# A change to a kernel

A Trainium2 kernel in raw Bass. Each change is traced through the code before it is run; then its result is given, and at the end why.

## The inputs

The reference program's inputs, by name, type and shape:

~~~text
x: float32 [16, 112, 256]
ctx_1024: float32 [16, 375, 256]
mask_Bx1xSxS2_ff1: float32 [16, 1, 112, 375]
g_xattn: float32 [2]
g_ffn: float32 [2]
L0_xattn_Wq: float32 [256, 1024]
L0_xattn_Wk: float32 [256, 1024]
L0_xattn_Wv: float32 [256, 1024]
L0_xattn_Wo: float32 [1024, 256]
L0_xattn_bo: float32 [256]
L0_ffn_w_gate: float32 [768, 256]
L0_ffn_w_up: float32 [768, 256]
L0_ffn_w_down: float32 [256, 768]
L1_xattn_wq_w: float32 [256, 256]
L1_xattn_wq_b: float32 [256]
L1_xattn_wk_w: float32 [256, 256]
L1_xattn_wk_b: float32 [256]
L1_xattn_wv_w: float32 [256, 256]
L1_xattn_wv_b: float32 [256]
L1_xattn_wo_w: float32 [256, 256]
L1_xattn_wo_b: float32 [256]
L1_ffn_norm_weight: float32 [256]
L1_ffn_router_w: float32 [8, 256]
L1_ffn_sw1: float32 [256, 1024]
L1_ffn_sb1: float32 [1024]
L1_ffn_sw2: float32 [1024, 256]
L1_ffn_sb2: float32 [256]
L1_ffn_ew1: float32 [8, 256, 1024]
L1_ffn_eb1: float32 [8, 1024]
L1_ffn_ew2: float32 [8, 1024, 256]
L1_ffn_eb2: float32 [8, 256]
~~~

## The kernel

This version passes the check below. Parts that the changes do not touch are left out, as marked.

~~~python
import concourse.bass as bass
from concourse import mybir
from contextlib import ExitStack
F32 = mybir.dt.float32
F16 = mybir.dt.float16
U32 = mybir.dt.uint32
I32 = mybir.dt.int32
ALU = mybir.AluOpType
ACT = mybir.ActivationFunctionType
AX = mybir.AxisListType
B, S, D, NC = 16, 112, 256, 375
T = B * S
KD = D // 128
NKV, KV = 3, 125
# ... lines 15 to 19 left out
OC0 = FF0 // 128
FF1 = 1024
# ... lines 22 to 33 stand in the diff
GW = TG * S
NP = H // 2
WS = 32.0
MAGIC = 12582912.0
QMAX = 32767.0
UQ = 65536.0
def wait(eng, sem, n):
    if not (isinstance(n, int) and n <= 0):
        eng.wait_ge(sem, n)
class Chain:
    def __init__(self, eng, sem):
        self.eng, self.sem, self.n = eng, sem, 0
# ... lines 46 to 49 left out
def make_allocators(nc, ctx):
    def sb(name, shape, dt=F32):
        return ctx.enter_context(nc.sbuf_tensor(name, shape, dt))
    def ps(name, shape, dt=F32):
        return ctx.enter_context(nc.psum_tensor(name, shape, dt))
    def sem(name):
        return ctx.enter_context(nc.semaphore(name))
# ... lines 57 to 65 left out
        sb, ps, sem = make_allocators(nc, ctx)
# ... lines 67 to 81 left out
def norm_phase(nc, tag, x_res, ident32, xh, xl, n_out=None, rms_w=None, quant=None, weights=((), 0), start=None,
               quantiser=None):
    with ExitStack() as ctx:
        sb, ps, sem = make_allocators(nc, ctx)
# ... lines 86 to 91 left out
        tmp = sb(f"{tag}_tmp", [S, B])
# ... lines 93 to 99 left out
        scaled, w_hi, w_lo, rms_in, tanh_done = (sem(f"{tag}_{n}") for n in (
            "scaled", "w_hi", "w_lo", "rms_in", "tanh_done"))
        chain, var_ready, std_ready = sem(f"{tag}_chain"), sem(f"{tag}_var_ready"), sem(f"{tag}_std_ready")
# ... lines 103 to 240 left out
def attention0_phase(nc, A, x_res, xh, xl, ident32, tanh_g, ctx16, start):
    SC = float(DH0) ** -0.5 / (WS * WS)
    PW = 384
    with ExitStack() as ctx:
        sb, ps, sem = make_allocators(nc, ctx)
# ... lines 246 to 256 left out
        gate = sb("a0_gate", [S, 1])
# ... lines 258 to 543 left out
        sb, ps, sem = make_allocators(nc, ctx)
# ... lines 545 to 552 left out
        gate = sb("f0_gate", [S, 1])
# ... lines 554 to 712 left out
class WeightQuantiser:
    NAMES = ("L0_ffn_w_up", "L0_ffn_w_gate", "L0_ffn_w_down")
    def __init__(self, nc, A, wup, wgt, wdn, ident32):
        self.nc, self.A, self.out, self.ident32 = nc, A, (wup, wgt, wdn), ident32
# ... lines 717 to 726 left out
         self.lo_done) = (sem(f"qw_{n}") for n in ("chain", "scales", "divided", "rounded", "whole", "ready",
                                                   "transposed", "hi_done", "lo_done"))
# ... lines 729 to 749 left out
        link = Chain(dve, self.chain)
# ... lines 751 to 779 left out
    def transpose(self, pe):
        for n, (m, k, c0, srcs) in enumerate(self.groups):
            pe.wait_ge(self.ready, m + 1)
            wait(pe, self.lo_done, n - 3)
            for i, s in enumerate(srcs):
                mm = self.nc.tensor.transpose(self.tp[:, n % 4, i * 128:(i + 1) * 128], self.q[:, s:s + 128],
# ... lines 786 to 793 left out
    def low(self, dve):
        for n, (m, k, c0, srcs) in enumerate(self.groups):
            w = 128 * len(srcs)
            dve.wait_ge(self.hi_done, n + 1)
# ... lines 798 to 804 stand in the diff
    HD = HG * DH1
    VW = DH1 + 1
    PW = 384
    with ExitStack() as ctx:
        sb, ps, sem = make_allocators(nc, ctx)
# ... lines 810 to 815 left out
        bias = sb("a1_bias", [128, 3, KD])
        bias_q = sb("a1_bias_q", [128, 2, KD])
        bo, bo_g = sb("a1_bo", [S, D]), sb("a1_bo_g", [S, D])
        gate = sb("a1_gate", [S, 1])
# ... lines 820 to 829 left out
        pt = sb("a1_pt", [KV, 2, 2, 2, NKV, 128], F16)
        nb = sb("a1_nb", [S, 2, 2])
# ... lines 832 to 838 stand in the diff
        ps_o = ps("a1_ps_o", [128, 512])
# ... lines 840 to 849 stand in the diff
        JOBS = [("K0", 1), ("K1", 1), ("OT", -1), ("W", -1), ("Q", 1), ("V0", 1), ("V1", 1), None]
# ... lines 851 to 863 left out
        def heads(p):
            base = 8 * (p // 4) + 4 * (p % 4 // 2) + p % 2
# ... lines 866 to 868 left out
        def _(sp):
            def load(b):
                if b >= 2:
                    sp.wait_ge(job_done, NUMBER["V1", b - 2] + 1)
                sp.dma_start(cx[:, b % 2, :, :, :].rearrange("p a k n -> p (a k n)"), ctx16[b]
                             ).then_inc(ctx_in[b % 2], 16)
                wait(sp, masked, NP * (b - 1))
                sp.dma_start(maskt[:, b % 2, :], A["mask"][b]).then_inc(mask_in[b % 2], 16)
# ... lines 877 to 885 stand in the diff
            for b in range(1, B):
# ... lines 887 to 1039 left out
                    probabilities_low(g - 1)
        @block.gpsimd
# ... lines 1042 to 1048 stand in the diff
            pool.wait_ge(own_made, 1)
            for r in range(4):
# ... lines 1051 to 1053 left out
            pool.wait_ge(bo_scaled, 1)
            for b in range(B):
                nc.gpsimd.tensor_tensor(x_res[:, b, :], x_res[:, b, :], bo_g[:], ALU.add).then_inc(bo_added, 1)
        @block.vector
        def _(dve):
# ... lines 1059 to 1120 left out
            nc.vector.tensor_scalar(bo_g[:], bo[:], tanh_g[0:S, 1:2], None, ALU.mult).then_inc(bo_scaled, 1)
# ... lines 1122 to 1125 left out
            for g in range(SLOTS):
                if g < G:
                    maxima(g)
                for name, b in slot_job(g):
# ... lines 1130 to 1149 stand in the diff
        idxf = sb("m_idxf", [S, B, 2])
        num_e, num_t = sb("m_num_e", [128, E]), sb("m_num_t", [128, MAXT])
# ... lines 1152 to 1191 stand in the diff
        block = ctx.enter_context(nc.Block())
        def source(c):
            return (E if c < 4 else c // 4 - 1), c % 4
        def place(part, c):
# ... lines 1196 to 1204 left out
        def scale_of(c):
            e, q = source(c)
            return nws[:, q:q + 1] if q < KD else WS
        @block.sync
# ... lines 1209 to 1233 stand in the diff
            nc.gpsimd.memset(before[:], 1.0).then_inc(numbered, 1)
            pool.wait_ge(numbered, 1)
            nc.gpsimd.affine_select(out=before[:], in_=before[:], compare_op=ALU.is_gt, fill=0.0, base=0,
                                    pattern=[[1, 128]], channel_multiplier=-1).then_inc(consts, 1)
            nc.gpsimd.memset(ones[:], 1.0).then_inc(consts, 1)
            nc.gpsimd.iota(num_e[:], pattern=[[1, E]], base=0, channel_multiplier=0,
                           allow_small_or_imprecise_dtypes=True).then_inc(consts, 1)
            nc.gpsimd.iota(num_t[:], pattern=[[1, MAXT]], base=0, channel_multiplier=0,
# ... lines 1242 to 1258 stand in the diff
                if g < 2:
                    pe.wait_ge(normed, TG * (g + 1))
                else:
                    pe.wait_ge(normed_act, TG * (g - 1))
                for k in range(KD):
                    j = g * KD + k
                    wait(pe, x_lo, j - 3)
                    for i in range(TG):
                        mm = nc.tensor.transpose(p2[:, j % 4, i * S:(i + 1) * S],
                                                 norm[:, g * TG + i, k * 128:(k + 1) * 128], ident32[0:S, 0:S])
                    mm.then_inc(x_transposed, 1)
            def route():
                pe.wait_ge(rw_ready, 1)
                pe.wait_ge(x_lo, NG * KD)
                for t in range(B):
                    tt, c = slice(t * S, (t + 1) * S), t * 2 * E
                    wide = [rw[:, k].rearrange("p a e -> p (a e)") for k in range(KD)]
                    nc.tensor.matmul(px[0:S, 0, c:c + 2 * E], xh[:, 0, tt], wide[0], start=True, stop=False)
                    for k in range(KD):
                        nc.tensor.matmul(px[0:S, 0, c:c + E], xl[:, k, tt], rw[:, k, 0, :], start=False, stop=False)
# ... lines 1279 to 1285 stand in the diff
                                          both[:].rearrange("p t e -> p (t e)"), start=True, stop=True)
                mm.then_inc(ranked, 1)
            def move_weights():
                pe.wait_ge(wts_ready, 1)
                pe.wait_ge(chain, COUNTED)
                for g in range(NG):
                    wait(pe, wt_lo, g - 1)
                    for i in range(TG):
# ... lines 1294 to 1299 stand in the diff
                if n == 0:
                    pe.wait_ge(w_lo, KD)
                wait(pe, relu_done, n - 1)
                jj = slice(j * 128, (j + 1) * 128)
                products(nc, p1[:, n % 2, 0:GW], [
                    (w1[0][k][:, SHARED, jj], w1[1][k][:, SHARED, jj], xh[:, k, g * GW:(g + 1) * GW],
                     xl[:, k, g * GW:(g + 1) * GW]) for k in range(KD)]).then_inc(up_done, 1)
            def second(n):
# ... lines 1308 to 1317 left out
                for i in range(TG):
                    ii, r = slice(i * S, (i + 1) * S), n % RING
                    for part, (a, b) in enumerate(((hh, 0), (hh, 1), (hl, 0))):
                        mm = nc.tensor.matmul(p2[0:S, i, 0:D], a[:, r, ii], w2[:, SHARED, j, b, :],
                                              start=(j == 0 and part == 0), stop=False)
                    if j == HC1 - 1:
                        for part, (a, b) in enumerate(((0, 0), (0, 1), (1, 0))):
                            mm = nc.tensor.matmul(p2[0:S, i, 0:D], wT[:, a, g * TG + i, :], b2[:, b], start=False,
# ... lines 1326 to 1332 left out
            for n in range(LAG, STEPS + LAG):
                if n < STEPS:
                    up(n)
                second(n - LAG)
                if n == RANK_AT:
# ... lines 1338 to 1343 stand in the diff
                act.wait_ge(arrived[c % LB], 16 * (c // LB + 1))
                if c >= NW - 4 + KD:
                    act.wait_ge(down_done, STEPS)
                elif c >= NW - 4:
                    act.wait_ge(up_done, STEPS)
                nc.scalar.activation(place(0, c), staged(c), ACT.Copy, scale=scale_of(c)).then_inc(w_hi, 1)
# ... lines 1350 to 1354 left out
            def hidden(n):
# ... lines 1356 to 1358 left out
                nc.scalar.activation(h32[:, n % 2, :], p1[:, n % 2, 0:GW], ACT.Relu, bias=b1[:, E, j:j + 1],
                                     scale=1.0 / WS).then_inc(relu_done, 1)
# ... lines 1361 to 1363 left out
            act.wait_ge(small_in, NSMALL)
            nc.scalar.activation(nws[:], nw[:], ACT.Copy, scale=WS).then_inc(nw_ready, 1)
            act.wait_ge(nw_ready, 1)
            for k in range(KD):
                nc.scalar.activation(rw[:, k, 0, :], rw32[:, k, :], ACT.Copy, scale=nws[:, k:k + 1]).then_inc(rw_hi, 1)
            split(0)
            act.wait_ge(var_ready, 1)
            nc.scalar.activation(small[:, 1, :], small[:, 0, :], ACT.Sqrt).then_inc(std_ready, 1)
# ... lines 1372 to 1378 stand in the diff
                nc.scalar.activation(norm[:, t, 0:D], norm[:, t, 0:D], ACT.Identity, bias=small[:, 7, t:t + 1],
                                     scale=small[:, 6, t:t + 1]).then_inc(normed_act, 1)
# ... lines 1381 to 1388 left out
            nc.scalar.activation(prob[:], lg[:], ACT.Exp, scale=-1.0 / WS).then_inc(exp_done, 1)
            hidden(2)
            split(3)
            for n in range(3, STEPS):
                hidden(n)
# ... lines 1394 to 1400 stand in the diff
                                             px[0:E, g % 2, 0:GW], ACT.Copy).then_inc(wt_hi, 1)
            for c in range(STEPS - 3, NW):
                split(c)
        @block.vector
        def _(dve):
            def split(c):
                dve.wait_ge(w_hi, c + 1)
                nc.vector.scalar_tensor_tensor(out=place(1, c), in0=staged(c), scalar=scale_of(c), in1=place(0, c),
                                               op0=ALU.mult, op1=ALU.subtract).then_inc(w_lo, 1)
            def low_x(g):
                for k in range(KD):
                    j = g * KD + k
                    dve.wait_ge(x_hi, j + 1)
                    nc.vector.tensor_tensor(xl[:, k, g * GW:(g + 1) * GW], p2[:, j % 4, 0:GW],
                                            xh[:, k, g * GW:(g + 1) * GW], ALU.subtract).then_inc(x_lo, 1)
            def low(n):
                dve.wait_ge(h_hi, n + 1)
# ... lines 1418 to 1428 stand in the diff
                    nc.vector.tensor_tensor(wT[0:E, 1, g * TG:(g + 1) * TG, :].rearrange("p t s -> p (t s)"),
                                            px[0:E, g % 2, 0:GW],
                                            wT[0:E, 0, g * TG:(g + 1) * TG, :].rearrange("p t s -> p (t s)"),
                                            ALU.subtract).then_inc(wt_lo, 1)
            stat = Chain(dve, stat_chain)
            link = Chain(dve, chain)
            bias = Chain(dve, bias_chain)
            var, std, rstd, var2, std2, r2, scale, shift = (small[:, i, :] for i in range(8))
# ... lines 1437 to 1458 left out
            reciprocal_root(var, std, rstd, 1)
            stat(nc.vector.tensor_tensor(tmp[:, :, 1], rstd, rstd, ALU.mult))
# ... lines 1461 to 1467 stand in the diff
            stat(nc.vector.tensor_tensor(scale, rstd, r2, ALU.mult))
            nc.vector.scalar_tensor_tensor(out=shift, in0=mv[:, :, 0], scalar=-1.0, in1=scale, op0=ALU.mult,
                                           op1=ALU.mult).then_inc(scale_ready, 1)
            dve.wait_ge(kept, 16 * B)
            for t in range(HALF):
                nc.vector.tensor_scalar(norm[:, t, 0:D], norm[:, t, 0:D], mv[:, t, 0:1], small[:, 6, t:t + 1],
                                        ALU.subtract, ALU.mult).then_inc(normed, 1)
# ... lines 1475 to 1496 left out
            for t in range(B):
                last = nc.vector.max_index(idx[:, t, :], top[:, t, :], prob[:, t, :])
# ... lines 1499 to 1505 stand in the diff
            link(nc.vector.tensor_tensor(den[:], top[:, :, 0], top[:, :, 1], ALU.add))
            nc.vector.tensor_tensor(both[:], hot[:, 0], hot[:, 1], ALU.add).then_inc(both_ready, 1)
            link(nc.vector.tensor_scalar(den[:], den[:], 1e-6, None, ALU.add))
# ... lines 1509 to 1522 stand in the diff
            nc.vector.tensor_copy(slot[:], px[0:S, 1, 0:B * E].rearrange("p (t e) -> p t e", t=B))
            src, turn = count[:], 0
            for step in (1, 2, 4, 8):
                dst = sums[:, turn]
                nc.vector.tensor_copy(dst[:, 0:step], src[:, 0:step])
                link(nc.vector.tensor_tensor(dst[:, step:], src[:, step:], src[:, 0:B - step], ALU.add))
                src, turn = dst, 1 - turn
            assert link.n == COUNTED + 3
            low(6)
            split(5)
            link(nc.vector.tensor_scalar(tiles[:], src[:, B - 1], 63.5, 1.0 / 128.0, ALU.add, ALU.mult))
            link(nc.vector.tensor_scalar(tiles[:], tiles[:], MAGIC, None, ALU.add))
            link(nc.vector.tensor_scalar(tiles[:], tiles[:], -MAGIC, None, ALU.add))
# ... lines 1536 to 1548 left out
            split(6)
            move_low()
# ... lines 1551 to 1558 stand in the diff
                    low(n)
                for c in CHUNKS.get(n, ()):
# ... lines 1561 to 1612 stand in the diff
            experts = [pe.snap(pe.value_load(tile_expert[0:1, n:n + 1], min_val=0, max_val=8 ** PACK - 1))
                       for n in range(NPACK)]
            w1f = [[w1[part][k][:].rearrange("p e n -> p (e n)") for k in range(KD)] for part in range(2)]
# ... lines 1616 to 1620 left out
            def transpose(i):
                pe.wait_ge(xt_in[i % XR], 16 * (i // XR + 1))
                wait(pe, x_lo, i - 1)
                for k in range(KD):
                    mm = nc.tensor.transpose(px[:, i % 2, k * 128:(k + 1) * 128],
# ... lines 1626 to 1667 left out
        def _(act):
# ... lines 1669 to 1672 left out
            def relu(i, j):
# ... lines 1674 to 1677 left out
                nc.scalar.activation(h32[:, 2 * (i % 2) + c, (j % 4) * 128:(j % 4 + 1) * 128],
                                     p1[:, 2 * (i % 2) + c, (j % 4) * 128:(j % 4 + 1) * 128], ACT.Relu,
                                     bias=tile_b1[:, i, j:j + 1], scale=1.0 / WS).then_inc(relu_done, 1)
# ... lines 1681 to 1697 left out
        def _(dve):
            def split_x(i):
# ... lines 1700 to 1714 stand in the diff
                nc.vector.tensor_tensor(hl[:, i % HR, c * 512:(c + 1) * 512], h32[:, 2 * (i % 2) + c, :],
# ... lines 1716 to 1732 stand in the diff
                if 1 <= i <= MAXT:
                    low(i - 1, 1)
                if i > LAG:
                    result(i - LAG - 1)
                if i + 1 < MAXT:
# ... lines 1738 to 1782 stand in the diff
        "x": g["x"].reshape(T, D),
        "ctxT": g["ctx_1024"].reshape(B * NC, D).T.reshape(KD, 128, B * NC),
# ... lines 1785 to 1789 left out
    w1 = np.concatenate([g["L1_ffn_ew1"], g["L1_ffn_sw1"][None]]).reshape(E + 1, KD, 128, FF1)
    w2 = np.concatenate([g["L1_ffn_ew2"], g["L1_ffn_sw2"][None]]).reshape(E + 1, HC1, 128, D)
# ... lines 1792 to 1815 left out
~~~

## The check

Each version is built for the chip and then run in the instruction-level simulator with its race detector on. The run must end, and the outputs must be finite and agree with the reference within bounds. A version can fail by a data race, a semaphore race, a deadlock, NaN or inf, wrong values, a read of memory that it has not written, or a refusal by the build. The simulator fills memory that was never written with NaN and refuses most reads of bytes that still belong to an earlier tile.

## Change 1, to the kernel above

~~~diff
--- before.py
+++ after.py
@@ -22,12 +22,12 @@
 HC1 = FF1 // 128
 E = 8
 MAXT = (2 * T + E * 127) // 128
-ROW = D + 1 + E
 PACK = 7
 NPACK = (MAXT + PACK - 1) // PACK
 W1N, W2N = KD * FF1, HC1 * D
 WN = W1N + W2N
 CH, LB = 1024, 3
+XR = 3
 QBLK = 32
 TG = 4
 NG = B // TG
@@ -798,7 +798,7 @@
             self.nc.vector.scalar_tensor_tensor(out=self.out[m][:, 1, k, c0:c0 + w], in0=self.tp[:, n % 4, 0:w],
                                                 scalar=WS, in1=self.out[m][:, 0, k, c0:c0 + w], op0=ALU.mult,
                                                 op1=ALU.subtract).then_inc(self.lo_done, 1)
-def attention1_phase(nc, A, x_res, xh, xl, ident32, ident16, tanh_g, ctx16, xg, out, kept, cleared):
+def attention1_phase(nc, A, x_res, xh, xl, ident32, ident16, tanh_g, ctx16, out, kept):
     SC = float(DH1) ** -0.5 / (WS * WS)
     FILL = -1.0e9 / SC
     HG = 8
@@ -832,7 +832,6 @@
         rinv = sb("a1_rinv", [S, H])
         on = sb("a1_on", [S, D])
         pad = sb("a1_pad", [S, 1])
-        zeros = sb("a1_zeros", [128, ROW])
         oth, otl = sb("a1_oth", [128, KD, S], F16), sb("a1_otl", [128, KD, S], F16)
         ps_s = ps("a1_ps_s", [128, 2, 512])
         ps_t = ps("a1_ps_t", [128, 4, 512])
@@ -840,10 +839,10 @@
         ps_j = ps("a1_ps_j", [128, 512])
         names = ("small_in", "zeroed", "own_made", "scored", "masked", "max_ready", "exp_done", "p_transposed",
                  "pt_hi", "hi_taken", "pt_lo", "pv_done", "job_done", "q_masked", "job_hi", "job_lo", "o_ready",
-                 "chain", "bias_ready", "bo_scaled", "bo_added", "zeros_made")
+                 "chain", "bias_ready", "bo_scaled", "bo_added")
         (small_in, zeroed, own_made, scored, masked, max_ready, exp_done, p_transposed, pt_hi, hi_taken, pt_lo,
-         pv_done, job_done, q_masked, job_hi, job_lo, o_ready, chain, bias_ready, bo_scaled, bo_added,
-         zeros_made) = (sem(f"a1_{n}") for n in names)
+         pv_done, job_done, q_masked, job_hi, job_lo, o_ready, chain, bias_ready, bo_scaled,
+         bo_added) = (sem(f"a1_{n}") for n in names)
         ctx_in = [sem(f"a1_ctx_in{i}") for i in range(2)]
         mask_in = [sem(f"a1_mask_in{i}") for i in range(2)]
         FIRST = [("K0", 0), ("Q", 0), ("K1", 0), ("V0", 0), ("V1", 0)]
@@ -877,9 +876,6 @@
             sp.dma_start(bias_in[:], A["L1_qkv_bT"]).then_inc(small_in, 16)
             load(0)
             sp.dma_start(bo[:], A["L1_xattn_wo_b"].partition_broadcast(S)).then_inc(small_in, 16)
-            sp.wait_ge(zeros_made, 1)
-            sp.dma_start(xg.rearrange("(p r) d -> p r d", p=128),
-                         zeros[:].unsqueeze(1).to_broadcast([128, MAXT, ROW])).then_inc(cleared, 16)
             def keep(b):
                 sp.wait_ge(job_lo, NUMBER["W", b] + 1)
                 sp.dma_start(out[b], x_res[:, b, :]).then_inc(kept, 16)
@@ -1042,7 +1038,6 @@
         def _(pool):
             for buffer in (qh, ql, pt, p32, vl):
                 nc.gpsimd.memset(buffer[:], 0.0).then_inc(zeroed, 1)
-            nc.gpsimd.memset(zeros[:], 0.0).then_inc(zeros_made, 1)
             nc.gpsimd.memset(vh[:], 1.0).then_inc(zeroed, 1)
             nc.gpsimd.tensor_scalar(neg16[:], ident16[:], -1.0, 0.0, ALU.mult, ALU.add).then_inc(zeroed, 1)
             nc.gpsimd.memset(own[:], 0.0).then_inc(own_made, 1)
@@ -1130,20 +1125,23 @@
                     low(name, b)
                 if 0 <= g - 2 < G and (g - 2) % NP == NP - 1:
                     normalise((g - 2) // NP)
-def moe_front_phase(nc, A, x_full, xh, xl, ident32, tanh_g, w1, w2, tile_expert, tile_hot, tile_b1, xg, out, kept,
-                    cleared):
+def moe_front_phase(nc, A, x_all, xh, xl, ident32, tanh_g, w1, w2, tile_expert, tile_b1, pick, share, target, xt32,
+                    xt_in, rows, out, kept):
     LAG, RING = 3, 4
     NW = 4 * (E + 1)
     SHARED = E - 1
     with ExitStack() as ctx:
         sb, ps, sem = make_allocators(nc, ctx)
-        norm = x_full
+        norm = x_all[0:S]
+        where = norm[:].rearrange("p t d -> p (t d)").bitcast(F16)
+        at_row = where[:, 0:2 * B * 128].rearrange("p (n r) -> p n r", r=128)
+        at_tile = where[:, 2 * B * 128:2 * B * (128 + 3 * MAXT)].rearrange("p (n a m) -> p n a m", a=3, m=MAXT)
         stage = sb("m_stage", [128, LB, CH])
         stats, mv = sb("m_stats", [S, B, 6]), sb("m_mv", [S, B, 2])
         small = sb("m_small", [S, 8, B])
         nw, nws = sb("m_nw", [128, KD]), sb("m_nws", [128, KD])
         rw32, rw = sb("m_rw32", [128, KD, E]), sb("m_rw", [128, KD, 2, E], F16)
-        b2_32, b2 = sb("m_b2_32", [E + 1, D]), sb("m_b2", [E + 1, 2, D], F16)
+        b2 = sb("m_b2", [E + 1, 2, D], F16)
         wT = sb("m_wT", [E + 1, 2, B, S], F16)
         lg, prob = sb("m_lg", [S, B, E]), sb("m_prob", [S, B, E])
         top, idx = sb("m_top", [S, B, 8]), sb("m_idx", [S, B, 8], U32)
@@ -1152,40 +1150,47 @@
         den, rden = sb("m_den", [S, B]), sb("m_rden", [S, B])
         hot = sb("m_hot", [S, 2, B, E])
         both = sb("m_both", [S, B, E], F16)
-        share = sb("m_share", [S, 2, B])
+        part = sb("m_part", [S, 2, B])
+        part16 = sb("m_part16", [S, 2, 2, B], F16)
+        pos_tile, pos_row = sb("m_pos_tile", [S, 2, B]), sb("m_pos_row", [S, 2, B], F16)
+        token, lane = sb("m_token", [S, 2, B], F16), sb("m_lane", [S, 128], F16)
+        found_token, unfilled = sb("m_found_token", [128, MAXT]), sb("m_unfilled", [128, MAXT])
+        tile_hot = sb("m_tile_hot", [128, MAXT, E])
         wts, tmp = sb("m_wts", [S, B, E]), sb("m_tmp", [S, B, E])
         before, ones = sb("m_before", [S, 128], F16), sb("m_ones", [S, 128], F16)
         sums = sb("m_sums", [128, 2, B, E])
         count = sb("m_count", [128, B, E])
         tiles, ends, base = sb("m_tiles", [128, E]), sb("m_ends", [128, 2, E]), sb("m_base", [128, E])
         slot, pos = sb("m_slot", [S, B, E]), sb("m_pos", [S, 2, B])
-        slot_idx = sb("m_slot_idx", [S, 2, B], U32)
         tile_ex = sb("m_tile_ex", [128, MAXT])
         digit, packed = sb("m_digit", [1, MAXT]), sb("m_packed", [1, NPACK])
         b1 = sb("m_b1", [128, E + 1, HC1])
-        bsel = sb("m_bsel", [128, MAXT, E])
-        reach = bsel[:, :, 0:E - 1]
+        reach = sb("m_reach", [128, MAXT, E - 1])[:]
+        bsel = x_all[:].rearrange("p t d -> p (t d)")[:, XR * D:XR * D + MAXT * HC1 * E].rearrange(
+            "p (m j e) -> p m j e", j=HC1, e=E)
         gate = sb("m_gate", [S, 1])
         h32 = sb("m_h32", [128, 2, GW])
         hh, hl = sb("m_hh", [128, RING, GW], F16), sb("m_hl", [128, RING, GW], F16)
-        x_old = sb("m_x_old", [S, TG, D])
+        y = sb("m_y", [S, TG, D])
+        b2_32 = y[0:E + 1, 0, :]
         p1 = ps("m_p1", [128, 2, 512])
         p2 = ps("m_p2", [128, TG, 512])
         px = ps("m_px", [128, 2, 512])
         names = ("consts", "small_in", "stat_chain", "var_ready", "std_ready", "scale_ready", "normed", "normed_act",
                  "nw_ready", "rw_hi", "rw_ready", "x_transposed", "x_hi", "x_lo", "logits", "summed", "exp_done",
                  "chain", "both_ready", "ranked", "wts_ready", "wt_moved", "wt_hi", "wt_lo", "b2_hi", "b2_ready",
-                 "slots_ready", "numbered", "scattered", "w_hi", "w_lo", "up_done", "relu_done", "h_hi", "h_lo",
+                 "parts_ready", "rows_placed", "tiles_placed", "located", "index_ready", "rows_out", "tile_hot_ready", "bias_made",
+                 "numbered", "w_hi", "w_lo", "up_done", "relu_done", "h_hi", "h_lo",
                  "down_done", "bias_chain", "added", "gate_made", "stored")
         (consts, small_in, stat_chain, var_ready, std_ready, scale_ready, normed, normed_act, nw_ready, rw_hi,
          rw_ready, x_transposed, x_hi, x_lo, logits, summed, exp_done, chain, both_ready, ranked, wts_ready,
-         wt_moved, wt_hi, wt_lo, b2_hi, b2_ready, slots_ready, numbered, scattered, w_hi, w_lo, up_done, relu_done,
+         wt_moved, wt_hi, wt_lo, b2_hi, b2_ready, parts_ready, rows_placed, tiles_placed, located, index_ready,
+         rows_out, tile_hot_ready, bias_made, numbered, w_hi, w_lo, up_done, relu_done,
          h_hi, h_lo, down_done, bias_chain, added, gate_made, stored) = (sem(f"m_{n}") for n in names)
         arrived = [sem(f"m_w_in{i}") for i in range(LB)]
-        old_in = sem("m_old_in")
         NSMALL = 16 * 4
         STEPS = NG * HC1
-        RANK_AT, MOVE_AT, COUNTED = 5, 8, 14
+        RANK_AT, MOVE_AT, FIND_AT, COUNTED = 5, 8, 12, 15
         CHUNKS = {4: [4], 6: [5], 8: [6], STEPS: [29], STEPS + 1: [30], STEPS + 2: [31], STEPS + 3: [32, 33]}
         CHUNKS.update({n: [n - 3] for n in range(10, STEPS)})
         HALF = B // 2
@@ -1209,25 +1214,22 @@
         def _(sp):
             sp.dma_start(nw[:], A["norm_wT"]).then_inc(small_in, 16)
             sp.dma_start(rw32[:], A["router_wT"]).then_inc(small_in, 16)
-            sp.dma_start(b2_32[:], A["b2"]).then_inc(small_in, 16)
+            sp.dma_start(b2_32, A["b2"]).then_inc(small_in, 16)
             sp.dma_start(b1[:], A["b1T"]).then_inc(small_in, 16)
-            def load_old(g):
-                wait(sp, stored, 16 * g)
-                sp.dma_start(x_old[:], out[g * TG:(g + 1) * TG].rearrange("t p d -> p t d")).then_inc(old_in, 16)
-            def store_new(g):
-                sp.wait_ge(added, TG * (g + 1))
-                sp.dma_start(out[g * TG:(g + 1) * TG].rearrange("t p d -> p t d"), x_old[:]).then_inc(stored, 16)
+            def store_rows(g):
+                if g < NG // 2:
+                    sp.wait_ge(normed, TG * (g + 1))
+                else:
+                    sp.wait_ge(normed_act, TG * (g + 1 - NG // 2))
+                sp.dma_start(rows.rearrange("(t p) d -> p t d", p=S)[:, g * TG:(g + 1) * TG], norm[:, g * TG:(g + 1) * TG]
+                             ).then_inc(rows_out, 16)
             for c in range(NW):
+                if c in (3, 4):
+                    store_rows(2 * (c - 3))
+                    store_rows(2 * (c - 3) + 1)
                 wait(sp, w_lo, c - LB + 1)
                 e, q = source(c)
                 sp.dma_start(stage[:, c % LB, :], A["w"][e][:, q * CH:(q + 1) * CH]).then_inc(arrived[c % LB], 16)
-                if c == 6:
-                    sp.wait_ge(kept, 16 * B)
-                    load_old(0)
-                if c in (14, 22, 30):
-                    store_new((c - 14) // 8)
-                    load_old((c - 14) // 8 + 1)
-            store_new(NG - 1)
             sp.wait_ge(stored, 16 * NG)
         @block.gpsimd
         def _(pool):
@@ -1242,17 +1244,33 @@
                            allow_small_or_imprecise_dtypes=True).then_inc(consts, 1)
             nc.gpsimd.memset(wT[:, 1], 0.0).then_inc(consts, 1)
             nc.gpsimd.memset(wT[:, 0], 1.0).then_inc(consts, 1)
-            nc.gpsimd.iota(norm[:, :, D], pattern=[[S, B]], base=-T, channel_multiplier=1,
-                           allow_small_or_imprecise_dtypes=True).then_inc(numbered, 1)
-            pool.wait_ge(numbered, 2)
-            pool.wait_ge(cleared, 16)
-            pool.wait_ge(slots_ready, 1)
-            pool.wait_ge(wts_ready, 1)
-            for t in range(B):
-                for i in range(2):
-                    nc.gpsimd.indirect_dma_start(xg, bass.IndirectOffsetOnAxis(slot_idx[:, i, t:t + 1], 0),
-                                                 norm[:, t, :], None).then_inc(scattered, 16)
-            pool.wait_ge(scattered, 2 * B * 16)
+            nc.gpsimd.iota(token[:], pattern=[[0, 2], [S, B]], base=1, channel_multiplier=1,
+                           allow_small_or_imprecise_dtypes=True).then_inc(consts, 1)
+            nc.gpsimd.iota(lane[:], pattern=[[1, 128]], base=0, channel_multiplier=0,
+                           allow_small_or_imprecise_dtypes=True).then_inc(consts, 1)
+            pool.wait_ge(rows_out, 16 * NG)
+            pool.wait_ge(index_ready, 1)
+            pool.wait_ge(located, 1)
+            for i in range(XR):
+                nc.gpsimd.indirect_dma_start(xt32[:, i, :], None, rows,
+                                             bass.IndirectOffsetOnAxis(pick[:, i:i + 1], 0)).then_inc(xt_in[i], 16)
+            def add_shared(g):
+                pool.wait_ge(added, TG * (g + 1))
+                nc.gpsimd.dma_start(out[g * TG:(g + 1) * TG].rearrange("t p d -> p t d"), y[:], accum_op=ALU.add
+                                    ).then_inc(stored, 16)
+            pool.wait_ge(tile_hot_ready, 1)
+            nc.gpsimd.tensor_tensor(bsel, tile_hot[:].unsqueeze(2).to_broadcast([128, MAXT, HC1, E]),
+                                    b1[:, 0:E, :].rearrange("p e j -> p j e").unsqueeze(1).to_broadcast(
+                                        [128, MAXT, HC1, E]), ALU.mult).then_inc(bias_made, 1)
+            for i, half in enumerate((4, 2, 1)):
+                pool.wait_ge(bias_made, i + 1)
+                nc.gpsimd.tensor_tensor(bsel[:, :, :, 0:half] if half > 1 else tile_b1[:].unsqueeze(3),
+                                        bsel[:, :, :, 0:half], bsel[:, :, :, half:2 * half], ALU.add
+                                        ).then_inc(bias_made, 1)
+            for g in range(NG):
+                add_shared(g)
+            for i in range(XR):
+                pool.wait_ge(xt_in[i], 16)
         @block.tensor
         def _(pe):
             def transpose(g):
@@ -1279,7 +1297,7 @@
                     mm = nc.tensor.matmul(px[0:S, 0, c:c + 2 * E], xh[:, 1, tt], wide[1], start=False, stop=True)
                 mm.then_inc(logits, 1)
             def rank():
-                pe.wait_ge(consts, 6)
+                pe.wait_ge(consts, 8)
                 pe.wait_ge(both_ready, 1)
                 for i, m in enumerate((before, ones)):
                     mm = nc.tensor.matmul(px[:, 1, i * B * E:(i + 1) * B * E], m[:],
@@ -1294,6 +1312,15 @@
                         mm = nc.tensor.transpose(px[0:E, g % 2, i * S:(i + 1) * S], wts[:, g * TG + i, :],
                                                  ident32[0:S, 0:S])
                     mm.then_inc(wt_moved, 1)
+            def find():
+                pe.wait_ge(wt_lo, NG)
+                pe.wait_ge(tiles_placed, 3)
+                for n in range(2 * B):
+                    pe.wait_ge(rows_placed, n // B + 1)
+                    mm = nc.tensor.matmul(px[:, 1, 0:3 * MAXT], at_row[:, n, :],
+                                          at_tile[:, n].rearrange("p a m -> p (a m)"), start=(n == 0),
+                                          stop=(n == 2 * B - 1))
+                mm.then_inc(located, 1)
             def up(n):
                 g, j = divmod(n, HC1)
                 pe.wait_ge(x_lo, KD * (g + 1))
@@ -1338,6 +1365,8 @@
                     rank()
                 if n == MOVE_AT:
                     move_weights()
+                if n == FIND_AT:
+                    find()
         @block.scalar
         def _(act):
             def split(c):
@@ -1372,7 +1401,7 @@
             split(1)
             act.wait_ge(var_ready, 2)
             nc.scalar.activation(small[:, 4, :], small[:, 3, :], ACT.Sqrt).then_inc(std_ready, 1)
-            nc.scalar.activation(b2[:, 0], b2_32[:], ACT.Copy, scale=WS).then_inc(b2_hi, 1)
+            nc.scalar.activation(b2[:, 0], b2_32, ACT.Copy, scale=WS).then_inc(b2_hi, 1)
             act.wait_ge(scale_ready, 1)
             act.wait_ge(kept, 16 * B)
             for t in range(HALF, B):
@@ -1394,7 +1423,7 @@
                 for c in CHUNKS.get(n, ()):
                     split(c)
                 if n == MOVE_AT:
-                    act.wait_ge(consts, 6)
+                    act.wait_ge(consts, 8)
                     for g in range(NG):
                         act.wait_ge(wt_moved, g + 1)
                         nc.scalar.activation(wT[0:E, 0, g * TG:(g + 1) * TG, :].rearrange("p t s -> p (t s)"),
@@ -1418,11 +1447,10 @@
                 nc.vector.tensor_tensor(hl[:, n % RING, :], h32[:, n % 2, :], hh[:, n % RING, :], ALU.subtract
                                         ).then_inc(h_lo, 1)
             def add(g):
-                dve.wait_ge(old_in, 16 * (g + 1))
                 dve.wait_ge(down_done, g * HC1 + HC1)
+                wait(dve, stored, 16 * g)
                 for i in range(TG):
-                    nc.vector.scalar_tensor_tensor(out=x_old[:, i, :], in0=p2[0:S, i, 0:D], scalar=gate[:],
-                                                   in1=x_old[:, i, :], op0=ALU.mult, op1=ALU.add).then_inc(added, 1)
+                    nc.vector.tensor_scalar(y[:, i, :], p2[0:S, i, 0:D], gate[:], None, ALU.mult).then_inc(added, 1)
             def move_low():
                 for g in range(NG):
                     dve.wait_ge(wt_hi, g + 1)
@@ -1461,7 +1489,7 @@
             stat(nc.vector.tensor_tensor(tmp[:, :, 1], tmp[:, :, 1], mv[:, :, 1], ALU.mult))
             nc.vector.tensor_scalar(var2, tmp[:, :, 1], 1e-8, None, ALU.add).then_inc(var_ready, 1)
             dve.wait_ge(b2_hi, 1)
-            nc.vector.scalar_tensor_tensor(out=b2[:, 1], in0=b2_32[:], scalar=WS, in1=b2[:, 0], op0=ALU.mult,
+            nc.vector.scalar_tensor_tensor(out=b2[:, 1], in0=b2_32, scalar=WS, in1=b2[:, 0], op0=ALU.mult,
                                            op1=ALU.subtract).then_inc(b2_ready, 1)
             dve.wait_ge(var_ready, 2)
             reciprocal_root(var2, std2, r2, 2)
@@ -1499,7 +1527,7 @@
             link(last)
             low(3)
             link(nc.vector.tensor_copy(idxf[:], idx[:, :, 0:2]))
-            dve.wait_ge(consts, 6)
+            dve.wait_ge(consts, 8)
             for i in range(2):
                 nc.vector.tensor_tensor(hot[:, i], num_e[0:S].unsqueeze(1).to_broadcast([S, B, E]),
                                         idxf[:, :, i:i + 1].to_broadcast([S, B, E]), ALU.is_equal)
@@ -1509,14 +1537,14 @@
             link(nc.vector.reciprocal(rden[:], den[:]))
             low(4)
             split(4)
-            link(nc.vector.tensor_tensor(share[:], top[:, :, 0:2].rearrange("p t i -> p i t"),
+            link(nc.vector.tensor_tensor(part[:], top[:, :, 0:2].rearrange("p t i -> p i t"),
                                          rden[:].unsqueeze(1).to_broadcast([S, 2, B]), ALU.mult))
-            nc.vector.tensor_tensor(wts[:], hot[:, 0], share[:, 0].unsqueeze(2).to_broadcast([S, B, E]), ALU.mult)
-            link(nc.vector.tensor_tensor(tmp[:], hot[:, 1], share[:, 1].unsqueeze(2).to_broadcast([S, B, E]),
+            nc.vector.tensor_tensor(wts[:], hot[:, 0], part[:, 0].unsqueeze(2).to_broadcast([S, B, E]), ALU.mult)
+            link(nc.vector.tensor_tensor(tmp[:], hot[:, 1], part[:, 1].unsqueeze(2).to_broadcast([S, B, E]),
                                          ALU.mult))
-            link(nc.vector.tensor_tensor(wts[:], wts[:], tmp[:], ALU.add))
-            nc.vector.tensor_scalar(norm[:, :, D + 1:ROW], wts[:], tanh_g[0:S, 3:4], 1.0 / WS, ALU.mult, ALU.mult
-                                    ).then_inc(wts_ready, 1)
+            nc.vector.tensor_tensor(wts[:], wts[:], tmp[:], ALU.add).then_inc(wts_ready, 1)
+            link(nc.vector.tensor_copy(part16[:, 0], part[:]))
+            link(nc.vector.tensor_tensor(part16[:, 1], part[:], part16[:, 0], ALU.subtract))
             low(5)
             dve.wait_ge(ranked, 1)
             link(nc.vector.tensor_copy(count[:], px[:, 1, B * E:2 * B * E].rearrange("p (t e) -> p t e", t=B)))
@@ -1551,8 +1579,25 @@
             for i in range(2):
                 link(nc.vector.tensor_tensor(tmp[:], hot[:, i], slot[:], ALU.mult))
                 link(nc.vector.tensor_reduce(pos[:, i], tmp[:], AX.X, ALU.add))
-            nc.vector.tensor_copy(slot_idx[:], pos[:]).then_inc(slots_ready, 1)
+            link(nc.vector.tensor_scalar(pos_tile[:], pos[:], -63.5, 1.0 / 128.0, ALU.add, ALU.mult))
+            link(nc.vector.tensor_scalar(pos_tile[:], pos_tile[:], MAGIC, None, ALU.add))
+            link(nc.vector.tensor_scalar(pos_tile[:], pos_tile[:], -MAGIC, None, ALU.add))
+            nc.vector.scalar_tensor_tensor(out=pos_row[:], in0=pos_tile[:], scalar=-128.0, in1=pos[:], op0=ALU.mult,
+                                           op1=ALU.add).then_inc(parts_ready, 1)
             low(9)
+            dve.wait_ge(rows_out, 16 * NG)
+            dve.wait_ge(x_transposed, NG * KD)
+            dve.wait_ge(parts_ready, 1)
+            link(nc.vector.tensor_tensor(at_tile[:, :, 0], num_t[0:S].unsqueeze(1).to_broadcast([S, 2 * B, MAXT]),
+                                         pos_tile[:].rearrange("p i t -> p (i t)").unsqueeze(2).to_broadcast(
+                                             [S, 2 * B, MAXT]), ALU.is_equal))
+            for a, value in ((1, part16[:, 0]), (2, part16[:, 1]), (0, token[:])):
+                nc.vector.tensor_tensor(at_tile[:, :, a], at_tile[:, :, 0], value.rearrange("p i t -> p (i t)").unsqueeze(
+                    2).to_broadcast([S, 2 * B, MAXT]), ALU.mult).then_inc(tiles_placed, 1)
+            for i in range(2):
+                nc.vector.tensor_tensor(at_row[:, i * B:(i + 1) * B, :], lane[:].unsqueeze(1).to_broadcast([S, B, 128]),
+                                        pos_row[:, i, :].unsqueeze(2).to_broadcast([S, B, 128]), ALU.is_equal
+                                        ).then_inc(rows_placed, 1)
             dve.wait_ge(gate_made, 1)
             for n in range(10, STEPS + LAG + 1):
                 if n < STEPS:
@@ -1561,52 +1606,50 @@
                     split(c)
                 if n % HC1 == LAG and n > LAG:
                     add(n // HC1 - 1)
-                if n == 12:
+                if n == 11:
                     bias(nc.vector.tensor_tensor(reach, num_t[:].unsqueeze(2).to_broadcast([128, MAXT, E - 1]),
                                                  run[:, 0:E - 1].unsqueeze(1).to_broadcast([128, MAXT, E - 1]),
                                                  ALU.is_ge))
                     bias(nc.vector.tensor_reduce(tile_ex[:], reach, AX.X, ALU.add))
-                if n == 13:
+                    nc.vector.tensor_tensor(tile_hot[:], num_e[:].unsqueeze(1).to_broadcast([128, MAXT, E]),
+                                            tile_ex[:].unsqueeze(2).to_broadcast([128, MAXT, E]), ALU.is_equal
+                                            ).then_inc(tile_hot_ready, 1)
+                if n == FIND_AT + 1:
+                    dve.wait_ge(located, 1)
+                    bias(nc.vector.tensor_copy(found_token[:], px[:, 1, 0:MAXT]))
+                    bias(nc.vector.tensor_copy(share[:], px[:, 1, MAXT:2 * MAXT]))
+                    nc.vector.tensor_scalar(pick[:], found_token[:], -1.0, 0.0, ALU.add, ALU.max).then_inc(index_ready, 1)
+                    bias(nc.vector.tensor_tensor(share[:], share[:], px[:, 1, 2 * MAXT:3 * MAXT], ALU.add))
+                    nc.vector.tensor_scalar(share[:], share[:], tanh_g[:, 3:4], 1.0 / WS, ALU.mult, ALU.mult)
+                    bias(nc.vector.tensor_scalar(unfilled[:], found_token[:], 0.0, float(T + 1), ALU.is_equal, ALU.mult))
+                    nc.vector.scalar_tensor_tensor(out=target[:], in0=found_token[:], scalar=-1.0, in1=unfilled[:],
+                                                   op0=ALU.add, op1=ALU.add)
+                if n == FIND_AT + 2:
                     bias(nc.vector.tensor_tensor(digit[:], digit[:], tile_ex[0:1, :], ALU.mult))
                     bias(nc.vector.tensor_reduce(packed[:], digit[:].rearrange("p (a b) -> p a b", b=PACK), AX.X,
                                                  ALU.add))
                     nc.vector.tensor_copy(tile_expert[:], packed[:])
-                    bias(nc.vector.tensor_tensor(tile_hot[:], num_e[:].unsqueeze(1).to_broadcast([128, MAXT, E]),
-                                                 tile_ex[:].unsqueeze(2).to_broadcast([128, MAXT, E]), ALU.is_equal))
-                if 14 <= n < 14 + HC1:
-                    bias(nc.vector.tensor_tensor(bsel[:], tile_hot[:],
-                                                 b1[:, 0:E, n - 14].unsqueeze(1).to_broadcast([128, MAXT, E]),
-                                                 ALU.mult))
-                    bias(nc.vector.tensor_reduce(tile_b1[:, :, n - 14], bsel[:], AX.X, ALU.add))
             for c in range(NW - 2, NW):
                 split(c)
-def routed_experts_phase(nc, w1, w2, tile_expert, tile_hot, tile_b1, xg, out, ident32):
-    XR, HR, YR = 3, 3, 3
+def routed_experts_phase(nc, w1, w2, tile_expert, tile_b1, pick, share, target, xt32, xt_in, rows, out, ident32):
+    HR, YR = 3, 3
     LAG = 2
     with ExitStack() as ctx:
         sb, ps, sem = make_allocators(nc, ctx)
-        xt32 = sb("e_xt32", [128, XR, ROW])
         xth, xtl = sb("e_xth", [128, 2, D], F16), sb("e_xtl", [128, 2, D], F16)
         h32 = sb("e_h32", [128, 4, 512])
         hh, hl = sb("e_hh", [128, HR, FF1], F16), sb("e_hl", [128, HR, FF1], F16)
         y, half = sb("e_y", [128, YR, D]), sb("e_half", [128, 2, D])
-        picked = sb("e_picked", [128, 2, E])
-        share, target = sb("e_share", [128, MAXT, 1]), sb("e_target", [128, MAXT, 1], U32)
         px = ps("e_px", [128, 2, 512])
         p1 = ps("e_p1", [128, 4, 512])
         p2 = ps("e_p2", [128, 2, 512])
         names = ("x_transposed", "x_hi", "x_lo", "up_done", "relu_done", "h_hi", "h_lo", "down_done", "half_ready",
-                 "y_ready", "y_out", "row_parts", "row_read")
-        (x_transposed, x_hi, x_lo, up_done, relu_done, h_hi, h_lo, down_done, half_ready, y_ready, y_out,
-         row_parts, row_read) = (sem(f"e_{n}") for n in names)
-        xt_in = [sem(f"e_xt_in{i}") for i in range(XR)]
+                 "y_ready", "y_out")
+        (x_transposed, x_hi, x_lo, up_done, relu_done, h_hi, h_lo, down_done, half_ready, y_ready,
+         y_out) = (sem(f"e_{n}") for n in names)
         block = ctx.enter_context(nc.Block())
         @block.sync
         def _(sp):
-            for i in range(MAXT):
-                wait(sp, x_transposed, i - XR + 1)
-                wait(sp, row_read, i - XR + 1)
-                sp.dma_start(xt32[:, i % XR, :], xg[i * 128:(i + 1) * 128, :]).then_inc(xt_in[i % XR], 16)
             sp.wait_ge(y_out, 16 * MAXT)
         @block.tensor
         def _(pe):
@@ -1700,15 +1743,6 @@
                 dve.wait_ge(x_hi, i + 1)
                 nc.vector.tensor_tensor(xtl[:, i % 2, :], px[:, i % 2, 0:D], xth[:, i % 2, :], ALU.subtract
                                         ).then_inc(x_lo, 1)
-            def read_row(i):
-                row, r = xt32[:, i % XR, :], i % 2
-                dve.wait_ge(xt_in[i % XR], 16 * (i // XR + 1))
-                wait(dve, row_read, i - 1)
-                nc.vector.tensor_tensor(picked[:, r, :], row[:, D + 1:ROW], tile_hot[:, i, :], ALU.mult
-                                        ).then_inc(row_parts, 1)
-                nc.vector.tensor_scalar(target[:, i, :], row[:, D:D + 1], float(T), None, ALU.add)
-                dve.wait_ge(row_parts, i + 1)
-                nc.vector.tensor_reduce(share[:, i, :], picked[:, r, :], AX.X, ALU.add).then_inc(row_read, 1)
             def low(i, c):
                 dve.wait_ge(h_hi, 2 * i + c + 1)
                 wait(dve, down_done, i - HR + 1)
@@ -1716,17 +1750,15 @@
                                         hh[:, i % HR, c * 512:(c + 1) * 512], ALU.subtract).then_inc(h_lo, 1)
             def low_half(i):
                 dve.wait_ge(down_done, i + 1)
-                dve.wait_ge(row_read, i + 1)
                 wait(dve, y_ready, i - 1)
-                nc.vector.tensor_scalar(half[:, i % 2, :], p2[:, i % 2, D:2 * D], share[:, i, :], None, ALU.mult
+                nc.vector.tensor_scalar(half[:, i % 2, :], p2[:, i % 2, D:2 * D], share[:, i:i + 1], None, ALU.mult
                                         ).then_inc(half_ready, 1)
             def result(i):
                 dve.wait_ge(half_ready, i + 1)
                 wait(dve, y_out, 16 * (i - YR + 1))
-                nc.vector.scalar_tensor_tensor(out=y[:, i % YR, :], in0=p2[:, i % 2, 0:D], scalar=share[:, i, :],
+                nc.vector.scalar_tensor_tensor(out=y[:, i % YR, :], in0=p2[:, i % 2, 0:D], scalar=share[:, i:i + 1],
                                                in1=half[:, i % 2, :], op0=ALU.mult, op1=ALU.add).then_inc(y_ready, 1)
             split_x(0)
-            read_row(0)
             for i in range(MAXT + LAG + 1):
                 if i > LAG:
                     low_half(i - LAG - 1)
@@ -1738,45 +1770,54 @@
                     split_x(i + 1)
                 if i < MAXT:
                     low(i, 0)
-                if i + 1 < MAXT:
-                    read_row(i + 1)
         @block.gpsimd
         def _(pool):
+            def gather(i):
+                pool.wait_ge(x_transposed, i - XR + 1)
+                nc.gpsimd.indirect_dma_start(xt32[:, i % XR, :], None, rows,
+                                             bass.IndirectOffsetOnAxis(pick[:, i:i + 1], 0)).then_inc(xt_in[i % XR], 16)
+            for i in range(XR, XR + LAG):
+                gather(i)
             for i in range(MAXT):
+                if i + XR + LAG < MAXT:
+                    gather(i + XR + LAG)
                 pool.wait_ge(y_ready, i + 1)
                 wait(pool, y_out, 16 * i)
                 nc.gpsimd.indirect_dma_start(out.rearrange("t p d -> (t p) d"),
-                                             bass.IndirectOffsetOnAxis(target[:, i, :], 0), y[:, i % YR, :], None,
+                                             bass.IndirectOffsetOnAxis(target[:, i:i + 1], 0), y[:, i % YR, :], None,
                                              bounds_check=T - 1, oob_is_err=False, compute_op=ALU.add
                                              ).then_inc(y_out, 16)
-def moe_phase(nc, A, x_full, xh, xl, ident32, tanh_g, xg, out, kept, cleared):
+def moe_phase(nc, A, x_all, xh, xl, ident32, tanh_g, rows, out, kept):
     with ExitStack() as ctx:
         sb, ps, sem = make_allocators(nc, ctx)
-        tile_hot = sb("tile_hot", [128, MAXT, E])
         tile_expert = sb("tile_expert", [1, NPACK], I32)
         tile_b1 = sb("tile_b1", [128, MAXT, HC1])
+        pick, target = sb("tile_pick", [128, MAXT], U32), sb("tile_target", [128, MAXT], U32)
+        share = sb("tile_share", [128, MAXT])
+        xt32 = x_all[:, 0:XR, :]
+        xt_in = [sem(f"tile_x_in{i}") for i in range(XR)]
         w1 = [[sb(f"w1{part}{k}", [128, E, FF1], F16) for k in range(KD)] for part in ("h", "l")]
         w2 = sb("w2", [128, E, HC1, 2, D], F16)
-        moe_front_phase(nc, A, x_full, xh, xl, ident32, tanh_g, w1, w2, tile_expert, tile_hot, tile_b1, xg, out, kept,
-                        cleared)
-        routed_experts_phase(nc, w1, w2, tile_expert, tile_hot, tile_b1, xg, out, ident32)
+        moe_front_phase(nc, A, x_all, xh, xl, ident32, tanh_g, w1, w2, tile_expert, tile_b1, pick, share, target, xt32,
+                        xt_in, rows, out, kept)
+        routed_experts_phase(nc, w1, w2, tile_expert, tile_b1, pick, share, target, xt32, xt_in, rows, out, ident32)
 def program(nc, A, out):
     with ExitStack() as ctx:
         sb, ps, sem = make_allocators(nc, ctx)
-        x_full = sb("x_res", [S, B, ROW])
-        x_res = x_full[:, :, 0:D]
+        x_all = sb("x_res", [128, B, D])
+        x_res = x_all[0:S]
         ident32, ident16 = sb("ident32", [128, 128]), sb("ident16", [128, 128], F16)
         gates, tanh_g = sb("gates", [128, 4]), sb("tanh_g", [128, 4])
         xh, xl = sb("xh", [128, KD, T], F16), sb("xl", [128, KD, T], F16)
-        xg = nc.dram_tensor("slots_in", (MAXT * 128, ROW), F32, kind="Internal").ap()
+        rows = nc.dram_tensor("normed_rows", (T, D), F32, kind="Internal").ap()
         ctx16 = nc.dram_tensor("ctx16", (B, 128, 2 * KD * NC), F16, kind="Internal").ap()
-        x_in, g_in, kept, cleared = sem("x_in"), sem("g_in"), sem("kept"), sem("cleared")
+        x_in, g_in, kept = sem("x_in"), sem("g_in"), sem("kept")
         setup_phase(nc, A, x_res, ident32, ident16, gates, x_in, g_in)
         attention0_phase(nc, A, x_res, xh, xl, ident32, tanh_g, ctx16, (x_in, g_in, gates, tanh_g))
         feed_forward0_phase(nc, A, x_res, xh, xl, ident32, tanh_g)
-        attention1_phase(nc, A, x_res, xh, xl, ident32, ident16, tanh_g, ctx16, xg, out, kept, cleared)
+        attention1_phase(nc, A, x_res, xh, xl, ident32, ident16, tanh_g, ctx16, out, kept)
         clear_semaphores(nc)
-        moe_phase(nc, A, x_full, xh, xl, ident32, tanh_g, xg, out, kept, cleared)
+        moe_phase(nc, A, x_all, xh, xl, ident32, tanh_g, rows, out, kept)
 def lay_out(inputs, np):
     g = {k: np.ascontiguousarray(v) for k, v in inputs.items()}
     a = {
~~~

### Trace

1. The hunks, in order.
- Constants: `ROW` goes, `XR = 3` becomes global.
- Attention 1: `zeros`, `zeros_made` and the clearing DMA on `cleared` go.
- Front set-up: `norm = x_all[0:S]`; `at_row`, `at_tile`, `bsel` and `xt32` alias `x_all`; `b2_32` aliases `y`. Small tiles and eight semaphores are new, two leave, and `COUNTED` is 15.
- SP: `store_rows` writes `rows`; the old-output loads and stores go.
- Pool: two iotas, three gathers, bias selection, accumulating DMAs into `out`.
- PE: `find()` in `px` bank 1.
- ACT and DVE: `consts` 8, `add`, `part16`, placement, decoding.
- Routed phase: gathers move to Pool; `read_row` goes.
- `moe_phase` and `program`: new buffers and arguments.

2. Sizes and aliases. `MAXT = (3584 + 1016)//128 = 35`. `x_all` holds 4096 fp32 (8192 fp16) per partition. `at_row` takes fp16 0..4095, `at_tile` 4096..7455, `xt32` fp32 0..767, `bsel` fp32 768..3007. All fit, and `xt32` and `bsel` are disjoint. For space, `x_all` drops from 16960 to 16384 bytes, `b2_32` drops 1024, and the new small tiles add less than these and the old `bsel` free. Attention 1 also shrinks. No sum is needed.

3. Names. The new strings run `b2_ready, parts_ready, rows_placed, tiles_placed, located, index_ready, rows_out, tile_hot_ready, bias_made, numbered`, and the unpacking has the same order. Front semaphores number 46 + 3, against 40 + 4 before; the routed phase loses five. Growth is small beside 256.

4. Does `COUNTED` agree? The old block linked `share`, `tmp`, `wts`: three. The new one links `part`, `tmp` and two `part16`: four. So 14 becomes 15, and `assert link.n == COUNTED + 3` holds. The wait on `COUNTED` still falls on the first of the four prefix links, issued after the `slot` copy out of bank 1. `wts_ready` now sits on the add itself; its operands are covered by the `tmp` link.

5. `consts`: affine_select, ones, `num_e`, `num_t`, two `wT` memsets, token, lane make 8. PE, ACT and DVE all wait for 8. `token = 1 + 112t + p` peaks at 1792, exact in fp16.

6. Are the stored rows final? `store_rows(0)` waits `normed` 4, (1) waits 8, (2) and (3) wait `normed_act` 4 and 8. HALF is 8, so every part is covered. These precede loading chunks 3 and 4. Chunks 0..2 are loaded without that condition, and printed ACT work before normalisation uses chunks 0 and 1. No cycle appears there. `rows` index `(t p)` equals 112t + p.

7. May DVE overwrite `norm` with `at_tile` and `at_row`? The readers are the row DMAs and the PE transposes. `dve.wait_ge(rows_out, 16 * NG)` demands 64 from four DMAs, the full total, and `x_transposed` 8 covers all transposes. ACT's writes precede `rows_out` through `normed_act`. The older reads by the `kept` DMAs precede both normalisers. The overlap is ordered.

8. Placement. `pos_tile` rounds (pos - 63.5)/128: pos 0 gives -0.496, so 0; 127 gives 0.496, so 0; 128 gives 0.504, so 1. `pos_row` stays in 0..127. The is_equal into column 0 is linked before three products read it. The product for a=0 comes last, so it overwrites column 0 after the other two were issued on the same queue. Could it overtake their reads? Likely not: the Trainium skill's VectorE page's stale-read warning concerns a read after a write, and here the writes follow reads. `parts_ready` is waited for before `pos_row` is read.

9. `find` at n=12 waits `wt_lo` 4, so bank 1's ACT and DVE readers are finished. It waits `tiles_placed` 3 and `rows_placed` 1 then 2. Each matmul has K=112, M=128, N=105, with start at n=0 and stop at n=31, one bank, one group. n = i*16 + t indexes both operands alike. DVE places before its n=10 iteration, needing rows, transposes, `parts_ready` and, ahead of them in its queue, `move_low` and `low(9)`, whose PE work (`move_weights` and up(9)) is issued before `find`, so PE's wait is satisfiable. DVE at n=12 needs `h_hi` 13, from up(12), issued before `find`. At n=13 it needs up(13), issued after `find`, and then `located`. No cycle.

10. Decoding. A filled slot gives found = token + 1; `pick` is the token and `target` is the token. An empty slot gives pick 0 and target -1 + 1793 = 1792, beyond `bounds_check` 1791, and its share is 0. Links stand after `found_token`, `share` and `unfilled`. The high and low fp16 halves restore the share, scaled by `tanh_g` and 1/WS as before.

11. Pool. It waits for `rows_out` 64, `index_ready` and `located` before the gathers write `xt32`, so PE has read `at_row`. `bsel` writes all 128 partitions, including 112..127 never written earlier. Is `b1` there? Pool has no `small_in` wait, but `tile_hot_ready` comes from DVE after `b2_hi`, which ACT signals after `NSMALL` = 64, covering `b1`. The halving steps wait `bias_made` 1, 2, 3, answering the GpSimd ordering rule. The views have three free dims and touch only SBUF.

12. Shared output. DVE `add` runs at n=11, 19, 27, 35. add(1) waits `stored` 16, which Pool issues after `added` 4; Pool's earlier waits are met by n=13. `b2_32` in `y` was last read by DVE before `b2_ready`, and by ACT before `b2_hi`, so add(0) is safe. The accumulate is on Pool, as the Trainium skill's DMA page requires, and its base in `out` was complete under `kept` 256 before `normed`. SP waits `stored` 64 before the phase ends.

13. Routed gathers. Slots 0..2 arrive in the front. gather(3) waits `x_transposed` 1, gather(4) waits 2, gather(5) at i=0 waits 3, a middle gather(20) waits 18, and gather(34) at i=29 waits 32. Each wait frees its slot, and 3..34 are all issued. Could Pool block itself before scatter 0? transpose(2) needs gather 2 and `x_lo` 1, neither tied to `y_out`; result(3) is the first to wait for scatter 0. In general scatter i waits for transpose i+2, whose `x_lo` wait is i+1, still ahead of result(i+3). PE's loop order is left out, but nothing printed makes transpose i+2 depend on scatter i, only on earlier scatters. `xt_in` is per slot, with one gather in flight on each.

14. Removed waits: `row_read` protected `share` and the row tail. `share` and `target` now come from the previous phase's block, and no DVE reader of `xt32` remains. `load_old` held the only SP `kept` wait, and step 12 supplies the replacement.

15. Forecast: a pass. The riskiest access is the reuse of `norm` as `at_row`/`at_tile` and then as `xt32`/`bsel`, closed by `rows_out` 64, `x_transposed` 8 and `pool.wait_ge(located, 1)`. Residual doubt lies with the builder's view of the fp16 iota with a zero step, the plain accumulating DMA, and the unprinted PE order.

Verdict before the run: it passes the check (chance of passing: 77 in 100).

### Result

The version passed the check. It also gave the right result on a Trainium2 chip.

## Why change 1 passed

A near version failed with a data race:

~~~text
PsumBankConflict: PSUM bank conflict (core 0): PE WRITE(m_px) and the earlier DVE READ(m_px) both use PSUM bank 7, partitions 0-31, and nothing orders them: the earlier instruction is DVE instruction #2458 and engine PE is only synchronized with DVE instructions through #2457.
Prior Instruction I-24970 : DVE TensorCopy wait:S[m_chain]>=14 out=[dt.float32@m_slot_set:[[128, 112], [1, 128]]] in=[dt.float32@m_px_set+512:[[1024, 112], [1, 128]]] 
[cut]
~~~

From that version to this one:

~~~diff
--- before.py
+++ after.py
@@ -1191,5 +1191,5 @@
         NSMALL = 16 * 4
         STEPS = NG * HC1
-        RANK_AT, MOVE_AT, FIND_AT, COUNTED = 5, 8, 12, 14
+        RANK_AT, MOVE_AT, FIND_AT, COUNTED = 5, 8, 12, 15
         CHUNKS = {4: [4], 6: [5], 8: [6], STEPS: [29], STEPS + 1: [30], STEPS + 2: [31], STEPS + 3: [32, 33]}
         CHUNKS.update({n: [n - 3] for n in range(10, STEPS)})
@@ -1556,5 +1556,5 @@
                 link(nc.vector.tensor_tensor(dst[:, step:], src[:, step:], src[:, 0:B - step], ALU.add))
                 src, turn = dst, 1 - turn
-            assert link.n == COUNTED + 4
+            assert link.n == COUNTED + 3
             low(6)
             split(5)
~~~

The easiest place to break was the PE wait on `COUNTED`. `move_weights` does `pe.wait_ge(chain, COUNTED)` and then transposes into `px[0:E, g % 2, ...]`, so g = 1 writes px bank 1. DVE reads that bank twice before it is free: the linked `count` copy, then the unlinked `slot` copy.

The old code linked `share`, `tmp` and `wts`; the new code links `part`, `tmp` and both `part16` results, one link more. `assert link.n == COUNTED + 3` follows the four prefix links. With 15, fourteen links therefore precede them, `count` being the fourteenth, and the fifteenth is the first prefix add, issued after `slot`. The DVE queue is strict FIFO by the Trainium skill's PSUM page, so that add's completion covers the `slot` read.

The near version kept 14 and made the assert `COUNTED + 4`: the assert held while PE was released by the `count` copy alone. The message names this: the `m_slot` copy waits for `m_chain` >= 14 and is DVE #2458, PE is ordered only through #2457, and both use bank 7, partitions 0-31. The rule comes from the message and the same page: two engines on one bank and quadrant must be ordered.

The reuse of `norm` is likewise closed by `rows_out` 64, `x_transposed` 8 and `located`.

The trace in hindsight. The forecast was right. Step 4 decided it: it counted three old links against four new ones, moved `COUNTED` from 14 to 15, and placed the awaited link after the `slot` copy out of bank 1.

Step 14 is false in "`load_old` held the only SP `kept` wait": `sp.wait_ge(kept, 16 * B)` stood under `if c == 6:`, before the call `load_old(0)`. Step 1 miscounts in "two leave": `slots_ready` and `scattered` leave the name list, and `old_in` leaves too, as the totals in step 3 show.

The pass settles the doubts about the zero-step fp16 iota and the plain accumulating DMA, both built and run, and the chip gave the right result. In step 13 the PE loop order was left out; the run shows no deadlock, but the order itself stays unprinted.

To carry over. When a change adds or removes a linked instruction before a wait on a fixed chain count, recount which instruction that value now names, and check that it comes after the last read of the PSUM bank being reused. An assert on the total can be adjusted to hold while the wait has slipped one instruction early.
